# A change to a kernel

A Trainium2 kernel in raw Bass. Each change is traced through the code before it is run; then its result is given, and at the end why.

## The inputs

From the reference program:

~~~python
kernel_name = 'mk_xattn_ffn_d1_seqx_r4_61b588'
~~~

The reference program's inputs, by name, type and shape:

~~~text
x: float32 [4, 1024, 256]
ctx_1024: float32 [4, 77, 256]
fside_Bx16_0: float32 [4, 16]
L0_xattn_ln1_w: float32 [256]
L0_xattn_ln1_b: float32 [256]
L0_xattn_ln2_w: float32 [256]
L0_xattn_ln2_b: float32 [256]
L0_xattn_Wq: float32 [256, 1024]
L0_xattn_Wkv: float32 [256, 2048]
L0_xattn_Wout: float32 [1024, 256]
L0_ffn_Wr: float32 [256, 9]
L0_ffn_Wg: float32 [9, 256, 704]
L0_ffn_Wu: float32 [9, 256, 704]
L0_ffn_Wd: float32 [9, 704, 256]
~~~

## The kernel

This version passes the check below. Parts that the changes do not touch are left out, as marked.

~~~python
import math
from contextlib import ExitStack
import concourse.bass as bass
from concourse import mybir
F32 = mybir.dt.float32
F32R = mybir.dt.float32r
F16 = mybir.dt.float16
I32 = mybir.dt.int32
U32 = mybir.dt.uint32
ALU = mybir.AluOpType
ACT = mybir.ActivationFunctionType
AX_X = mybir.AxisListType.X
P = 128
B, S, D = 4, 1024, 256
M, H, DH = 77, 16, 64
INNER = H * DH
E, FI = 9, 704
KT = D // P
T = B * S // P
TB = S // P
HK = H * M
EX = E + 1
HKE = HK + EX
DE = D + EX
KC = (HK + P - 1) // P
KLAST = HK - (KC - 1) * P
PAIRS = H // 2
BM = B * M
CR = (BM + P - 1) // P
EPS = 1e-5
QK_SCALE = float(DH) ** -0.5
BATCH_ROWS = [[(max(r * P, b * M) - r * P, min(r * P + P, b * M + M) - r * P, b)
               for b in range(B) if max(r * P, b * M) < min(r * P + P, b * M + M)] for r in range(CR)]
BATCH_PARTS = [[(i0, i1, b) for r0, r1, b in rows for i0, i1 in ((r0, r1 - (r1 - r0) % 16), (r1 - (r1 - r0) % 16, r1)) if i0 < i1]
# ... lines 35 to 45 stand in the diff
HEADS_IN_BANK = 512 // M
SCORE_BANKS = [(h, min(h + HEADS_IN_BANK, H)) for h in range(0, H, HEADS_IN_BANK)]
PT_GROUPS = [(c, min(c + 4, KC)) for c in range(0, KC, 4)]
NG = len(PT_GROUPS)
W = 256
WB = W // P
# ... lines 52 to 63 left out
GATE, TOKEN = D, D + 1
ROW = D + 2
FC = (FI + P - 1) // P
# ... lines 67 to 72 left out
PIECES = [(n * FI, (n + 1) * FI) for n in range(2 * KT)] + [(GUCOLS, WCOLS - D), (WCOLS - D, WCOLS)]
# ... lines 74 to 78 left out
for pair in range(NP):
    TILES.append((WB, pair))
    if pair in SINGLES_AFTER:
        TILES.append((1, SINGLES_AFTER.index(pair)))
# ... lines 83 to 89 left out
def half_of(t):
    return 0 if t < EARLY else t % 2
def gate_pieces_to(t):
# ... lines 93 to 99 stand in the diff
        def sem(name):
            return ctx.enter_context(nc.semaphore(name))
        def sb(name, shape, dt=F32, on=ctx):
            return on.enter_context(nc.sbuf_tensor(name, shape, dt))
        banks = ctx.enter_context(nc.psum_tensor("banks", [P, 8, 512], F32))
        bank = [banks[:, i, :] for i in range(8)]
# ... lines 106 to 110 left out
        res1 = sb("res1", [P, WB, D], F32, late)
        late.close()
        xs = sb("xs", [P, T * D])
        wout_from = T * D - PAIRS * DE
        wout_sb = xs[:, wout_from:].rearrange("p (c n) -> p c n", c=PAIRS)
        v_from = wout_from - PAIRS * BM
        v_whole = xs[:, v_from:v_from + PAIRS * P * (CR - 1)].rearrange("p (r c n) -> p r c n", r=CR - 1, c=PAIRS)
        v_last = xs[:, v_from + PAIRS * P * (CR - 1):wout_from].rearrange("p (c n) -> p c n", c=PAIRS)
        v_t = [v_whole[:, r] for r in range(CR - 1)] + [v_last]
        ident = sb("ident", [P, P])
        ones = sb("ones", [P, P])
        before = sb("before", [P, P], F16)
        ones_h = sb("ones_h", [P, P], F16)
        blank = sb("blank", [P, WB, ROW])
# ... lines 125 to 136 left out
        wr_sb = sb("wr_sb", [P, KT, EX])
        wr_sum = sb("wr_sum", [P, EX])
# ... lines 139 to 172 left out
        zn = [sb(f"zn{i}", [P, D], F32, att) for i in range(2)]
# ... lines 174 to 177 left out
        x_odd = sb("x_odd", [P, T], F32, att)
        x_off = sb("x_off", [P, T], F32, att)
        x_rstd = sb("x_rstd", [P, T], F32, att)
# ... lines 181 to 190 stand in the diff
        prep = ExitStack()
        wq_head = sb("wq_head", [P, PAIRS, 2, D], F32, prep)
        k_head = sb("k_head", [P, PAIRS, 2, BM], F32, prep)
        early = ExitStack()
        wkv_sb = sb("wkv_sb", [P, KT, 2 * INNER], F32, early)
# ... lines 196 to 206 stand in the diff
        early.close()
        val_st = [sb(f"val_st{i}", [P, STORE_HEADS, DE], F32, prep) for i in range(STORE_BUFFERS)]
        prep.close()
# ... lines 210 to 212 left out
        late_f = sb("late_f", [P, 2, KC, DE], F32, whole)
        whole.close()
        valmat_hi = sb("valmat_hi", [P, 2, KC, DE], F32R, att)
        whole = ExitStack()
        valmat_f = sb("valmat_f", [P, 2, KC, DE], F32, whole)
        whole.close()
        valmat_lo = sb("valmat_lo", [P, 2, KC, DE], F32R, att)
# ... lines 220 to 302 left out
        wq_loaded = sem("wq_loaded")
        wout_loaded = sem("wout_loaded")
        wout_turned_loaded = sem("wout_turned_loaded")
        wr_cols_hi = sem("wr_cols_hi")
        wr_cols_split = sem("wr_cols_split")
        small_loaded = sem("small_loaded")
        consts_zero = sem("consts_zero")
        consts_made = sem("consts_made")
# ... lines 311 to 317 stand in the diff
        x_lack_made = sem("x_lack_made")
# ... lines 319 to 324 stand in the diff
        val_moved = [sem(f"val_moved{i}") for i in range(2)]
        mat_made = sem("mat_made")
        mat_hi = sem("mat_hi")
# ... lines 328 to 396 left out
        gu_done = sem("gu_done")
        silu_done = sem("silu_done")
        hid_ready = sem("hid_ready")
# ... lines 400 to 407 stand in the diff
        SOON_STORES = STORES // CR * (CR - 1)
        SOON_VALS = SOON_STORES * STORE_PAIRS
        MATS = H * KT
# ... lines 411 to 427 left out
        def prep_bank(n):
            return bank[n % 4]
# ... lines 430 to 445 left out
        VAL_CHUNKS = [(0, 3), (3, 6), (6, KC - 1), (KC - 1, KC)]
        def val_chunk(vals, b, g):
            c0, c1 = VAL_CHUNKS[g]
# ... lines 449 to 451 left out
        def turned_chunks(c0, c1):
            return [(P, c0, c1)]
        def turned_bank(t, g, rows, m0, m1):
            return banks[0:rows, 3 + (t * NG + g) % 2, m0 * P:m1 * P].rearrange("p (c n) -> p c n", n=P)
        def val_banks(m):
            first = 2 * (m % 2) if m < SOON_VALS else 3 + 3 * (m % 2)
            return banks[:, first:first + 2, 0:DE]
        def late_vals(s):
            return range(SOON_VALS + s * LATE_VALS, min(SOON_VALS + (s + 1) * LATE_VALS, VALS))
        def result_bank(t, a):
            if t == NT - 1 and a:
                return bank[7 - t % 2][:, 0:D]
            return bank[6 + t % 2][:, a * D:(a + 1) * D]
        block = ctx.enter_context(nc.Block())
        @block.sync
        def _(sp):
            rows = ctx_rows.rearrange("b k d -> (b k) d")
# ... lines 469 to 482 stand in the diff
            def load_x(i):
                t0, t1 = X_PARTS[i]
                sp.dma_start(xs[:, t0 * D:t1 * D].rearrange("p (t d) -> p t d", d=D),
# ... lines 486 to 501 left out
            def store_sums(t0, t1, stored=sums_stored):
                sp.wait_ge(att_added, t1)
                sp.dma_start(out[t0 * P:t1 * P, :].rearrange("(t p) d -> p t d", p=P),
                             xs[:, t0 * D:t1 * D].rearrange("p (t d) -> p t d", d=D)).then_inc(stored, 16)
# ... lines 506 to 521 left out
            for i in range(SPARE // W):
                at = E * REGION + i * W
                sp.dma_start(expert_in[at:at + W, :].rearrange("(a p) d -> p a d", p=P), blank[:]).then_inc(spare_stored, 16)
            sp.dma_start(out[B * S:, :].rearrange("(a p) d -> p a d", p=P), blank[:, :, 0:D]).then_inc(sums_stored, 16)
# ... lines 526 to 533 left out
            def load_gate_up(e, to, loaded, needed=None):
                gate, up = (w[bass.ds(e, 1), :, :].rearrange("a (k p) f -> p (a k) f", p=P) for w in (wg, wu))
                to = gate_up_of(to)
                sp.dma_start(to[:, :, 0:FI], gate, cond=needed).then_inc(loaded, 16)
                sp.dma_start(to[:, :, FI:FI + FHALF], up[:, :, FULL:FI], cond=needed).then_inc(loaded, 16)
                sp.dma_start(to[:, :, FI + FHALF:GU], up[:, :, 0:FULL], cond=needed).then_inc(loaded, 16)
            def load_down(e, to, loaded, needed=None):
                rows = wd[bass.ds(e, 1), :, :].rearrange("a f n -> (a f) n")
                to = down_of(to)
                sp.dma_start(to[:, 0:FC - 1, :], rows[0:FULL, :].rearrange("(c p) n -> p c n", p=P), cond=needed).then_inc(loaded, 16)
                for n in range(2):
                    sp.dma_start(to[n * FHALF:(n + 1) * FHALF, FC - 1, :], rows[FULL:FI, :], cond=needed).then_inc(loaded, 16)
# ... lines 546 to 562 left out
            def load_pair_gate_up(pair):
                e, to, needed = pair_place(pair)
                load_gate_up(e, to, wgu_loaded[pair % WEIGHT_SLOTS], needed)
            def load_pair_down(pair):
                e, to, needed = pair_place(pair)
# ... lines 568 to 644 left out
        def _(pool):
            nc.gpsimd.memset(ident[:], 0.0).then_inc(consts_zero, 1)
            nc.gpsimd.memset(ones[:], 1.0).then_inc(consts_zero, 1)
            nc.gpsimd.memset(minus_half[:], -0.5).then_inc(consts_zero, 1)
            nc.gpsimd.memset(eps[:], EPS).then_inc(consts_zero, 1)
            nc.gpsimd.memset(blank[:], 0.0).then_inc(consts_zero, 1)
            nc.gpsimd.memset(wr_sb[:, :, E:], 0.0).then_inc(consts_zero, 1)
            nc.gpsimd.memset(euler[:], math.e).then_inc(consts_zero, 1)
            pool.wait_ge(consts_zero, 7)
            nc.gpsimd.affine_select(out=ident[:], in_=ident[:], compare_op=ALU.not_equal, fill=1.0, base=0,
                                    pattern=[[-1, P]], channel_multiplier=1).then_inc(consts_made, 1)
            nc.gpsimd.affine_select(out=before_f, in_=ones[:], compare_op=ALU.is_gt, fill=0.0, base=0,
                                    pattern=[[1, P]], channel_multiplier=-1).then_inc(consts_made, 1)
            for to, step, n in ((expert_ids, 1, E), (region_start, REGION, E), (picks_sum, REGION // P, E), (tile_ids, 1, NP)):
                nc.gpsimd.iota(to[:], pattern=[[step, n]], base=0, channel_multiplier=0,
# ... lines 660 to 664 left out
            for to, first in ((tile_steps, 0), (half_steps, P)):
                nc.gpsimd.iota(to[:], pattern=[[W, MAX_TILES]], base=first, channel_multiplier=0,
                               allow_small_or_imprecise_dtypes=True).then_inc(consts_made, 1)
            for to, first, n in ((token_ids[:], 0, T), (blank[:, :, TOKEN], B * S, WB)):
                nc.gpsimd.iota(to, pattern=[[P, n]], base=first, channel_multiplier=1,
                               allow_small_or_imprecise_dtypes=True).then_inc(blank_made, 1)
            pool.wait_ge(consts_made, 2)
            nc.gpsimd.tensor_copy(before[:], before_f).then_inc(consts_made, 1)
# ... lines 673 to 678 stand in the diff
                own = slice(b * TB, (b + 1) * TB)
                done = b * X_CHAIN
                mean, odd, var = (z[:, own] for z in (x_mean, x_odd, x_var))
                pool.wait_ge(x_counted, b + 1)
                nc.gpsimd.tensor_tensor(odd, x_stats[:, own, 4], x_stats[:, own, 1], ALU.subtract).then_inc(x_chain, 1)
                nc.gpsimd.tensor_tensor(var, x_stats[:, own, 2], x_stats[:, own, 5], ALU.add).then_inc(x_chain, 1)
                nc.gpsimd.tensor_tensor(mean, x_stats[:, own, 1], x_stats[:, own, 4], ALU.add).then_inc(x_chain, 1)
                pool.wait_ge(x_chain, done + 2)
                nc.gpsimd.tensor_tensor(odd, odd, odd, ALU.mult).then_inc(x_chain, 1)
                nc.gpsimd.tensor_scalar(var, var, 4.0 / D, None, ALU.mult).then_inc(x_chain, 1)
                pool.wait_ge(x_chain, done + 5)
                nc.gpsimd.tensor_tensor(var, var, odd, ALU.add).then_inc(x_chain, 1)
            def x_root(b, part):
# ... lines 692 to 694 left out
                nc.gpsimd.tensor_scalar(x_var[:, cols], x_var[:, cols], (1.0 + EPS) / 4, EPS * EPS, ALU.mult, ALU.add).then_inc(x_chain, 1)
                pool.wait_ge(x_chain, done + 1)
                nc.gpsimd.tensor_tensor(x_rstd[:, cols], x_var[:, cols], minus_half[:, 0:TB // 2], ALU.pow).then_inc(x_chain, 1)
            def x_offset(b):
# ... lines 699 to 705 left out
                nc.gpsimd.tensor_scalar(off, off, -0.5, 1.0, ALU.mult, ALU.add).then_inc(x_off_made, 1)
                nc.gpsimd.tensor_scalar(mean, mean, 0.5, None, ALU.mult).then_inc(x_chain, 1)
            def x_lacks(b):
                own = slice(b * TB, (b + 1) * TB)
                pool.wait_ge(x_chain, b * X_CHAIN + X_CHAIN)
                nc.gpsimd.tensor_tensor(x_mean[:, own], x_dev[:, own], x_mean[:, own], ALU.subtract).then_inc(x_lack_begun, 1)
                if not b:
                    pool.wait_ge(prep_moved, PREP)
                pool.wait_ge(x_lack_begun, b + 1)
                nc.gpsimd.tensor_tensor(x_lack[:, own, :], x_mean[:, own].unsqueeze(2).to_broadcast([P, TB, E]),
                                        wr_sum[:, 0:E].unsqueeze(1).to_broadcast([P, TB, E]), ALU.mult).then_inc(x_lack_made, 1)
# ... lines 717 to 726 left out
            def second_row(t, c):
                row = xn[c % 4]
                nc.gpsimd.tensor_copy(row[:, 1, 0:D], row[:, 0, 0:D]).then_inc(rows_made, 1)
                nc.gpsimd.tensor_copy(row[:, :, TOKEN], token_ids[:, bass.ds(t, 1)].to_broadcast([P, 2])).then_inc(rows_made, 1)
# ... lines 731 to 742 left out
            def gate_sum(t, c):
                pool.wait_ge(gap_exp_done, t + 1)
                nc.gpsimd.tensor_tensor(gate_den[c % 2][:], gap_exp[c % 2][:], ones[:, 0:1], ALU.add).then_inc(gate_den_made, 1)
# ... lines 746 to 752 left out
            def y_root(t):
                pool.wait_ge(y_stats_made, t + 1)
                nc.gpsimd.tensor_tensor(y_var[:], y_mv[:, 1:2], eps[:], ALU.add).then_inc(y_var_made, 1)
# ... lines 756 to 810 left out
            def add_results(t):
                i = t % 2
                for a in range(TILES[t][0]):
                    pool.wait_ge(res_ready, BLOCKS_TO[t] + a + 1)
                    nc.gpsimd.indirect_dma_start(out, bass.IndirectOffsetOnAxis(ap=tok_id[:, t % NOTES, a:a + 1], axis=0),
                                                 res[i][:, a, :], None, compute_op=ALU.add).then_inc(added, 16)
# ... lines 817 to 825 left out
        def _(act):
            def round_kv(pieces):
                for i in pieces:
                    act.wait_ge(wkv_loaded[i], 16)
                    nc.scalar.activation(wkv_hi[:, :, KV_PIECES[i]], wkv_sb[:, :, KV_PIECES[i]], ACT.Copy).then_inc(wkv_hi_made, 1)
            act.wait_ge(consts_zero, 7)
            nc.scalar.activation(wq_head[:].rearrange("p c i n -> p (c i) n"),
                                 ones[:, 0:1].unsqueeze(1).to_broadcast([P, H, D]), ACT.Copy, scale=1.0 / D).then_inc(halves_filled, 1)
# ... lines 834 to 836 left out
            nc.scalar.activation(c_t[:, 0, :], prep_bank(0)[:, 0:BM], ACT.Identity,
                                 bias=ln_cols[:, 1, 0:1], scale=ln_cols[:, 0, 0:1]).then_inc(act_turned, 1)
            act.wait_ge(act_turned, 1)
            nc.scalar.activation(c_parts[0][:, 0, :], c_t[:, 0, :], ACT.Copy).then_inc(ctx_hi, 1)
# ... lines 841 to 860 stand in the diff
                                               wr_sb[:, k, :].unsqueeze(1).to_broadcast([P, B, EX]), ACT.Copy)
                ins.then_inc(wr_cols_hi, 1)
            def val_move(m):
# ... lines 864 to 868 left out
                nc.scalar.activation(staging(n)[0:rows, 2 * c:2 * c + 2, :], val_banks(m)[0:rows], ACT.Copy).then_inc(val_moved[m % 2], 1)
            def normed_plus_one(t, i):
                act.wait_ge(x_off_made, t // TB + 1)
                nc.scalar.activation(zn[i][:], xs[:, t * D:(t + 1) * D], ACT.Identity,
                                     bias=x_off[:, t:t + 1], scale=x_rstd[:, t:t + 1]).then_inc(zn_ready, 1)
            def turn_move(s, c):
                act.wait_ge(turn_done, s + 2)
                nc.scalar.activation(zn_t[(c + 1) % 2][0][:], bank[5][:, 0:KT * P].rearrange("p (k n) -> p k n", n=P),
                                     ACT.Copy).then_inc(turn_moved, 1)
            for m in range(MATS):
# ... lines 879 to 883 left out
                nc.scalar.activation(keymat[0][:, :, at:at + M], mat_bank(m)[:, 0:BM].rearrange("p (b k) -> p b k", b=B),
                                     ACT.Copy).then_inc(mat_hi, 1)
# ... lines 886 to 893 left out
            def softmax_exp(t, c, i):
                act.wait_ge(row_min_made, t * len(SCORE_BANKS) + i + 1)
                h0, h1 = SCORE_BANKS[i]
                for h in range(h0, h1):
                    ins = nc.scalar.activation(prob[c % 2][:, h * M:(h + 1) * M], bank[i][:, (h - h0) * M:(h - h0 + 1) * M],
                                               ACT.Exp, bias=row_min[c % 2][:, h:h + 1], scale=-1.0,
                                               accum_out=row_sum[c % 2][:, h:h + 1])
                ins.then_inc(exp_done, 1)
            def val_round(b, g):
                act.wait_ge(valmat_loaded, (b + 1) * VAL_LOAD)
                nc.scalar.activation(val_chunk(valmat_hi, b, g), val_chunk(valmat_f, b, g), ACT.Copy).then_inc(valmat_hi_made, 1)
            def prob_round(t, c, g):
                act.wait_ge(prob_turned, t * NG + (g + 1))
                c0, c1 = PT_GROUPS[g]
                for rows, m0, m1 in turned_chunks(c0, c1):
                    ins = nc.scalar.activation(prob_t[c % 2][0][0:rows, m0:m1, :],
                                               turned_bank(c, g, rows, m0 - c0, m1 - c0), ACT.Copy)
                ins.then_inc(prob_moved, 1)
# ... lines 912 to 964 left out
            def early_round(u):
# ... lines 966 to 968 left out
                for c0, c1 in UNIT_COLS[u]:
                    ins = nc.scalar.activation(hi[:, :, c0:c1], src[:, :, c0:c1], ACT.Copy)
# ... lines 971 to 1074 left out
        def _(pe):
            def fill(n):
                if n >= 4:
                    pe.wait_ge(prep_moved, n - 3)
                return prep_bank(n)
            def idle(n):
# ... lines 1081 to 1088 stand in the diff
            for k in range(KT):
                for r in range(CR):
                    rows = context_rows(r)
                    mm = nc.tensor.transpose(bank[k][:, r * P:r * P + rows], c_sb[0:rows, r, k * P:(k + 1) * P],
                                             ident[0:rows, 0:rows])
                mm.then_inc(ctx_made, 1)
            idle(IDLE[1])
            pe.wait_ge(ctx_split, KT)
            def turned_kv(to, c):
                for k in range(KT):
                    mm = product(to[:, 0:BM], [w[:, k, c * P:(c + 1) * P] for w in (wkv_hi, wkv_lo)],
                                 [x[:, k, :] for x in c_parts], k == 0, k == KT - 1)
                return mm
            def turned_keys(c):
                pe.wait_ge(wkv_split, 1 if c < PAIRS // 2 else 3)
                if c >= 4:
                    pe.wait_ge(keys_moved, c - 3)
                turned_kv(bank[4 + c % 4], c).then_inc(keys_made, 1)
            def turned_values(c):
                pe.wait_ge(wkv_split, 2 if c < PAIRS // 2 else 4)
                turned_kv(fill(PREP_V + c), PAIRS + c).then_inc(prep_made, 1)
            for c in range(4):
                turned_keys(c)
            for c in range(4):
                turned_values(c)
# ... lines 1114 to 1136 stand in the diff
                group, r = store_place(n)
# ... lines 1138 to 1144 stand in the diff
                    half = slice(i * DH, (i + 1) * DH)
                    mm = nc.tensor.matmul(val_banks(m)[0:rows, i, :], v_t[r][half, c, :], wout_sb[half, c, :],
                                          start=True, stop=True)
                mm.then_inc(val_made, 1)
            def turn(s, c):
                if c >= 0:
                    pe.wait_ge(turn_moved, s + 1)
                    pe.wait_ge(zn_split, s + 1)
                pe.wait_ge(zn_ready, s + 2)
# ... lines 1154 to 1162 stand in the diff
                    for moved in val_moved:
                        pe.wait_ge(moved, SOON_VALS // 2)
                if m >= 4:
                    pe.wait_ge(mat_lo, m - 3)
                nc.tensor.matmul(mat_bank(m)[:, 0:BM], wq_head[:, h // 2, h % 2, k * P:(k + 1) * P], k_head[:, h // 2, h % 2, :],
# ... lines 1168 to 1171 left out
            def scores(s, c, i):
                h0, h1 = SCORE_BANKS[i]
                cols = (h1 - h0) * M + (EX if h1 == H else 0)
                for k in range(KT):
                    at = k * HKE + h0 * M
                    mm = product(bank[i][:, 0:cols], [z[:, k, :] for z in zn_t[c % 2]],
                                 [z[:, s // TB, at:at + cols] for z in keymat], k == 0, k == KT - 1)
                return mm
            def turn_probs(t, c, g):
                c0, c1 = PT_GROUPS[g]
                if c * NG + g >= 2:
                    pe.wait_ge(prob_split, t * NG + (g - 1))
                for m in range(c0, c1):
                    n = P if m < KC - 1 else KLAST
                    mm = nc.tensor.transpose(bank[3 + (c * NG + g) % 2][0:n, (m - c0) * P:(m - c0 + 1) * P],
                                             prob[c % 2][:, m * P:m * P + n], ident[:])
                mm.then_inc(prob_turned, 1)
            def tok_turn(t):
# ... lines 1190 to 1195 left out
                for k in range(KT):
                    for a in range(blocks):
                        mm = nc.tensor.transpose(turned_tokens(t)[:, k, a * P:(a + 1) * P], tok[i][:, a, k * P:(k + 1) * P], ident[:])
                mm.then_inc(tok_turned, 1)
# ... lines 1200 to 1207 left out
            def gate_up(t, u, between=None):
# ... lines 1209 to 1213 left out
                for f in range(2 * u, 2 * u + 2):
# ... lines 1215 to 1217 left out
                    for at, col in starts:
                        for k in range(KT):
                            mm = product(unit_banks(t, u)[:, f % 2, at:at + W], [x[:, k, col:col + P] for x in w],
                                         [x[:, k, :] for x in tok_t[i]], k == 0, k == KT - 1)
                mm.then_inc(gu_done, 1)
            def attend(t, c, g):
                pe.wait_ge(prob_split, t * NG + (g + 1))
                half = t // TB % 2
                for m in range(*PT_GROUPS[g]):
                    n = P if m < KC - 1 else KLAST
                    mm = product(bank[6][:, 0:DE], [p[0:n, m, :] for p in prob_t[c % 2]],
                                 [v[0:n, half, m, :] for v in (valmat_hi, valmat_lo)], m == 0, m == KC - 1)
                return mm
            def ranks(t):
                pe.wait_ge(picks_ready, t + 1)
                nc.tensor.matmul(bank[7][:, 16:16 + E], before[:], picks[:], start=True, stop=False)
                mm = nc.tensor.matmul(bank[7][:, 16:16 + E], ones_h[:], picks_sum[:], start=False, stop=True)
                if t == T - 1:
                    nc.tensor.matmul(bank[7][:, 32:32 + E], ones_h[:], picks[:], start=True, stop=False)
                    mm = nc.tensor.matmul(bank[7][:, 32:32 + E], ones_h[:], picks_sum[:], start=False, stop=True)
                mm.then_inc(ranks_done, 1)
            def step(s, c):
# ... lines 1240 to 1272 left out
                if has(s, 2):
                    if c > 2:
                        pe.wait_ge(att_added, s - 2)
                    for g in range(NG):
                        if (s - 2) % TB == 0:
                            pe.wait_ge(valmat_split, (s - 2) // TB * len(VAL_CHUNKS) + 2 + g)
                        mm = attend(s - 2, c - 2, g)
# ... lines 1280 to 1289 left out
            def single_gate_up(t):
# ... lines 1291 to 1294 left out
                for n in range(3):
# ... lines 1296 to 1298 left out
                    to = unit_banks(t, n // 2)[:, n % 2, 0:cols.stop - cols.start]
                    for k in range(KT):
                        mm = product(to, [tokens_t(t, part)[:, k, :] for part in range(2)], [x[:, k, cols] for x in w], k == 0, k == KT - 1)
                    if n:
                        mm.then_inc(gu_done, 1)
            def hid_turn(t):
                whole, fifth, half = turned_hid(t)
                pe.wait_ge(hid_made, UNITS_TO[t] + 2)
                for c in range(FC - 2):
                    mm = nc.tensor.transpose(whole[:, c, :], single_hid[:, c * P:(c + 1) * P], ident[:])
                mm.then_inc(hid_turned, 1)
                nc.tensor.transpose(fifth, single_hid[:, FULL - P:FULL], ident[:])
                nc.tensor.transpose(half, single_hid[:, FULL:FI], ident[:]).then_inc(hid_turned, 1)
            def down(t):
# ... lines 1313 to 1323 left out
                to = [result_bank(t, a) for a in range(blocks)]
# ... lines 1325 to 1328 left out
                def last_inner(a):
                    for x in w:
                        mm = nc.tensor.matmul(to[a], h[a][0][:, FC - 1, :], x[:, FC - 1, :], start=False, stop=x is w[1])
# ... lines 1332 to 1341 left out
                for a in range(blocks):
                    inner(a, 0, FC - 1)
                    mm = last_inner(a)
                mm.then_inc(down_done, 1)
# ... lines 1346 to 1373 left out
        def _(dve):
            def settle():
                dve.drain()
# ... lines 1377 to 1382 left out
            for r in range(CR):
                rows = context_rows(r)
                nc.vector.bn_aggr(c_mv[0:rows, r, :], c_stats[0:rows, r, :])
# ... lines 1386 to 1392 stand in the diff
                rows = context_rows(r)
                ins = nc.vector.tensor_scalar(c_sb[0:rows, r, :], c_sb[0:rows, r, :], c_mv[0:rows, r, 0:1], c_rstd[0:rows, r:r + 1],
                                              ALU.subtract, ALU.mult)
            ins.then_inc(ctx_normed, 1)
            def rest_kv(pieces):
                for i in pieces:
                    cols = KV_PIECES[i]
                    dve.wait_ge(wkv_hi_made, i + 1)
                    nc.vector.tensor_tensor(wkv_lo[:, :, cols], wkv_sb[:, :, cols], wkv_hi[:, :, cols].bitcast(F32),
                                            ALU.subtract).then_inc(wkv_split, 1)
            rest_kv(range(1))
            dve.wait_ge(ctx_made, 2)
            nc.vector.tensor_scalar(c_t[:, 1, :], prep_bank(1)[:, 0:BM], ln_cols[:, 0, 1:2], ln_cols[:, 1, 1:2],
                                    ALU.mult, ALU.add).then_inc(dve_turned, 1)
            for k in range(KT):
                dve.wait_ge(ctx_hi, k + 1)
                nc.vector.tensor_tensor(c_parts[1][:, k, :], c_t[:, k, :], c_parts[0][:, k, :].bitcast(F32),
                                        ALU.subtract).then_inc(ctx_split, 1)
# ... lines 1411 to 1433 stand in the diff
                    other = slice((1 - i) * DH, (2 - i) * DH)
                    keys = bank[4 + c % 4][own, 0:BM].rearrange("p (b k) -> p b k", b=B)
                    for rows, by in ((own, side_scale), (other, side_shift)):
                        ins = nc.vector.tensor_tensor(k_head[rows, c, i, :].rearrange("p (b k) -> p b k", b=B), keys,
                                                      by[own, :, 2 * c + i].unsqueeze(2).to_broadcast([DH, B, M]), ALU.mult)
                ins.then_inc(keys_moved, 1)
            def mat_rest(m):
# ... lines 1441 to 1445 left out
                nc.vector.tensor_tensor(lo, src, hi.bitcast(F32), ALU.subtract).then_inc(mat_lo, 1)
            def token_stats(t0, t1):
                for t in range(t0, t1):
                    dve.wait_ge(x_loaded[next(i for i, part in enumerate(X_PARTS) if t < part[1])], 16)
                    ins = nc.vector.bn_stats(x_stats[:, t, :], xs[:, t * D:(t + 1) * D])
                if t1 % TB == 0:
                    ins.then_inc(x_counted, 1)
# ... lines 1453 to 1469 left out
            def zn_rest(s, c):
                dve.wait_ge(turn_moved, s + 2)
                to = zn_t[(c + 1) % 2]
                nc.vector.tensor_tensor(to[1][:], bank[5][:, 0:KT * P].rearrange("p (k n) -> p k n", n=P), to[0][:].bitcast(F32),
                                        ALU.subtract).then_inc(zn_split, 1)
            for m in range(X_OFF_AT, MATS):
                if m == X_OFF_AT:
                    dve.wait_ge(wr_cols_hi, 1)
                    for k in range(KT):
                        hi, lo = (z[:, :, k * HKE + HK:(k + 1) * HKE] for z in keymat)
                        ins = nc.vector.tensor_tensor(lo, wr_sb[:, k, :].unsqueeze(1).to_broadcast([P, B, EX]), hi.bitcast(F32),
                                                      ALU.subtract)
                    ins.then_inc(wr_cols_split, 1)
# ... lines 1483 to 1485 left out
            def val_rest(b, g):
                dve.wait_ge(valmat_hi_made, b * len(VAL_CHUNKS) + g + 1)
                nc.vector.tensor_tensor(val_chunk(valmat_lo, b, g), val_chunk(valmat_f, b, g), val_chunk(valmat_hi, b, g).bitcast(F32),
                                        ALU.subtract).then_inc(valmat_split, 1)
            def prob_rest(t, c, g):
                c0, c1 = PT_GROUPS[g]
                dve.wait_ge(prob_moved, t * NG + (g + 1))
                for rows, m0, m1 in turned_chunks(c0, c1):
                    hi, lo = (p[0:rows, m0:m1, :] for p in prob_t[c % 2])
                    ins = nc.vector.tensor_tensor(lo, turned_bank(c, g, rows, m0 - c0, m1 - c0), hi.bitcast(F32), ALU.subtract)
                ins.then_inc(prob_split, 1)
# ... lines 1497 to 1504 left out
            def normalise(t, c):
# ... lines 1506 to 1508 left out
                nc.vector.tensor_scalar(xn[c % 4][:, 0, 0:D], xs[:, bass.ds(t * D, D)], y_mv[:, 0:1], y_rstd[:],
                                        ALU.subtract, ALU.mult).then_inc(xn_ready, 1)
# ... lines 1511 to 1714 left out
            def early_rest(u):
                dve.wait_ge(early_hi, u + 1)
                hi, lo, src = (gate_up_of(w) for w in (wgt_hi[0], wgt_lo[0], spare_wgt))
                for c0, c1 in UNIT_COLS[u]:
                    ins = nc.vector.tensor_tensor(lo[:, :, c0:c1], src[:, :, c0:c1], hi[:, :, c0:c1].bitcast(F32), ALU.subtract)
# ... lines 1720 to 1874 left out
_INS = ["x", "ctx_1024", "fside_Bx16_0", "L0_xattn_ln1_w", "L0_xattn_ln1_b", "L0_xattn_ln2_w", "L0_xattn_ln2_b",
        "L0_xattn_Wq", "L0_xattn_Wkv", "L0_xattn_Wout", "L0_ffn_Wr", "L0_ffn_Wg", "L0_ffn_Wu", "L0_ffn_Wd"]
def kernel(**inputs):
    import numpy as np
    import concourse.bacc as bacc
    from concourse.bass_utils import run_bass_kernel_spmd
    nc = bacc.Bacc("TRN2", target_bir_lowering=False, num_devices=1)
    arrays, args = {}, []
    for name in _INS:
        a = np.ascontiguousarray(inputs[name])
        arrays[f"in_{name}"] = a
        args.append(nc.dram_tensor(f"in_{name}", a.shape, mybir.dt.from_np(a.dtype), kind="ExternalInput").ap())
# ... lines 1887 to 1892 stand in the diff
    return r.results[0]["result"][:B * S].reshape(B, S, D)
~~~

## The check

Each version is built for the chip and then run in the instruction-level simulator with its race detector on. The run must end, and the outputs must be finite and agree with the reference within bounds. A version can fail by a data race, a semaphore race, a deadlock, NaN or inf, wrong values, a read of memory that it has not written, or a refusal by the build. The simulator fills memory that was never written with NaN and refuses most reads of bytes that still belong to an earlier tile. The race detector takes semaphore waits and drains, with what follows from them, as order. Queue order serves between TensorE's matmuls and transposes, except in the row-tile case below; on another engine it does not order a compute instruction's write after an earlier compute instruction's read, whatever the distance. It also counts as data races, when nothing orders them, two engines on one PSUM bank and 32-partition quadrant, reads included; two matmuls from different row tiles of one tiling mode into one bank and quadrant; and two Pool instructions in which different Q7 cores both read or both write the same 16 partitions, the cores being counted from each operand's start partition. A wait on an engine's compute instruction covers its earlier compute instructions. Most reads of SBUF or PSUM bytes last written under another tensor's name are refused, padding included.

## Change 1, to the kernel above

~~~diff
--- before.py
+++ after.py
@@ -35,11 +35,12 @@
                for rows in BATCH_ROWS]
 KV_PIECES = [slice(n * INNER + i * INNER // 2, n * INNER + (i + 1) * INNER // 2) for i in range(2) for n in range(2)]
 X_PARTS = [(0, TB), (TB, TB + 6), (TB + 6, 2 * TB), (2 * TB, 3 * TB), (3 * TB, T)]
+WQ_PARTS = [(0, PAIRS // 2), (PAIRS // 2, PAIRS)]
+CONST_AT = (3, 5)
 STATS_DONE = 4
 VALS_FROM = 4
 STORE_HEADS = 4
 STORE_BUFFERS = 4
-MIX_AT = 4
 LATE_VALS = 4
 IDLE = (24, 28)
 POOL_GAPS = 2
@@ -93,7 +94,7 @@
     return (t - EARLY) * 2 * KT
 def down_pieces_to(t):
     return (t - EARLY) * (len(PIECES) - 2 * KT)
-def program(nc, x, ctx_rows, fside, ln1_w, ln1_b, ln2_w, ln2_b, wq, wkv, wout, wr, wg, wu, wd, wout_turned, out):
+def program(nc, x, ctx_rows, fside, ln1_w, ln1_b, ln2_w, ln2_b, wq, wkv, wout, wr, wg, wu, wd, wout_turned, wq_turned, out):
     valmat_dram = nc.dram_tensor("valmat_dram", (B, H, M, DE), F32).ap()
     expert_in = nc.dram_tensor("expert_in", (ROWS, ROW), F32).ap()
     with ExitStack() as ctx:
@@ -181,10 +182,12 @@
         prep = ExitStack()
         wkv_hi = sb("wkv_hi", [P, KT, 2 * INNER], F32R, prep)
         wkv_lo = sb("wkv_lo", [P, KT, 2 * INNER], F32R, prep)
-        wq_sb = sb("wq_sb", [P, KT, INNER], F32, prep)
+        wq_sb = sb("wq_sb", [P, PAIRS, D], F32, prep)
+        wq_gap = sb("wq_gap", [P, PAIRS, D], F32, prep)
+        ln2_rows = sb("ln2_rows", [P, 2, D], F32, prep)
+        wq_const = sb("wq_const", [P, PAIRS], F32, prep)
         c_sb = sb("c_sb", [P, CR, D], F32, prep)
         c_t = sb("c_t", [P, KT, BM], F32, prep)
-        mix = sb("mix", [P, KT, D], F32, prep)
         wout_t = sb("wout_t", [P, KT, INNER], F32, prep)
         prep.close()
         keymat = [sb(f"keymat_{n}", [P, B, KT * HKE], F32R, att) for n in ("hi", "lo")]
@@ -196,11 +199,10 @@
         c_stats = sb("c_stats", [P, CR, 6], F32, early)
         c_mv = sb("c_mv", [P, CR, 2], F32, early)
         c_rstd = sb("c_rstd", [P, CR], F32, early)
-        ln_rows = sb("ln_rows", [4 * KT, P], F32, early)
+        ln_rows = sb("ln_rows", [2 * KT, P], F32, early)
         side_row = sb("side_row", [1, B * H], F32, early)
         c_parts = [sb(f"c_{n}", [P, KT, BM], F32R, early) for n in ("hi", "lo")]
-        ln_cols = sb("ln_cols", [P, 4, KT], F32, early)
-        q_mix = sb("q_mix", [P, KT], F32, early)
+        ln_cols = sb("ln_cols", [P, 2, KT], F32, early)
         side = sb("side", [P, B, H], F32, early)
         side_scale = sb("side_scale", [P, B, H], F32, early)
         side_shift = sb("side_shift", [P, B, H], F32, early)
@@ -311,7 +313,12 @@
         ctx_stats = sem("ctx_stats")
         ctx_rstd = sem("ctx_rstd")
         ctx_normed = sem("ctx_normed")
-        mix_made = sem("mix_made")
+        ln2_loaded = sem("ln2_loaded")
+        ln2_gap_made = sem("ln2_gap_made")
+        wq_gap_made = sem("wq_gap_made")
+        wq_scaled = sem("wq_scaled")
+        wq_const_made = sem("wq_const_made")
+        router_made = sem("router_made")
         x_counted = sem("x_counted")
         x_chain = sem("x_chain")
         x_lack_begun = sem("x_lack_begun")
@@ -319,6 +326,7 @@
         halves_filled = sem("halves_filled")
         prep_made = sem("prep_made")
         prep_moved = sem("prep_moved")
+        heads_made = sem("heads_made")
         keys_made = sem("keys_made")
         keys_moved = sem("keys_moved")
         val_made = sem("val_made")
@@ -400,8 +408,8 @@
         down_done = sem("down_done")
         res_ready = sem("res_ready")
         PREP_V = 0
-        PREP_WQ = PREP_V + PAIRS
-        PREP = PREP_WQ + PAIRS
+        PREP = PREP_V + PAIRS + 1
+        router_bank = bank[(PREP - 1) % 4]
         STORE_PAIRS = STORE_HEADS // 2
         STORES = H // STORE_HEADS * CR
         VALS = STORES * STORE_PAIRS
@@ -469,14 +477,16 @@
             whole = (CR - 1) * P
             sp.dma_start(c_sb[:, 0:CR - 1, :], rows[0:whole].rearrange("(r p) d -> p r d", p=P)).then_inc(ctx_loaded, 16)
             sp.dma_start(c_sb[0:BM - whole, CR - 1, :], rows[whole:]).then_inc(ctx_loaded, 16)
-            for i, v in enumerate((ln1_w, ln1_b, ln2_w, ln2_b)):
+            for i, v in enumerate((ln1_w, ln1_b)):
                 sp.dma_start(ln_rows[i * KT:(i + 1) * KT, :], v.rearrange("(k p) -> k p", p=P)).then_inc(small_loaded, 16)
             sp.dma_start(side_row[:], fside.rearrange("b h -> (b h)").unsqueeze(0)).then_inc(small_loaded, 16)
             for i, cols in enumerate(KV_PIECES):
                 sp.dma_start(wkv_sb[:, :, cols], wkv.rearrange("(k p) n -> p k n", p=P)[:, :, cols]
                              ).then_inc(wkv_loaded[i], 16)
+            for i, v in enumerate((ln2_w, ln2_b)):
+                sp.dma_start(ln2_rows[:, i, :], v.unsqueeze(0).to_broadcast([P, D])).then_inc(ln2_loaded, 16)
             sp.dma_start(wr_sb[:, :, 0:E], wr.rearrange("(k p) e -> p k e", p=P)).then_inc(wr_loaded, 16)
-            sp.dma_start(wq_sb[:], wq.rearrange("(k p) n -> p k n", p=P)).then_inc(wq_loaded, 16)
+            sp.dma_start(wq_sb[:], wq_turned).then_inc(wq_loaded, 16)
             sp.dma_start(wout_t[:], wout_turned.rearrange("(k p) c -> p k c", p=P)).then_inc(wout_turned_loaded, 16)
             sp.dma_start(wout_sb[:, :, 0:D], wout.rearrange("(c p) n -> p c n", p=P)).then_inc(wout_loaded, 16)
             tokens = x.rearrange("b (t p) d -> p (b t) d", p=P)
@@ -673,6 +683,17 @@
             nc.gpsimd.tensor_copy(ones_h[:], ones[:]).then_inc(consts_made, 1)
             pool.wait_ge(ctx_stats, 1)
             nc.gpsimd.tensor_tensor(c_rstd[:], c_rstd[:], minus_half[:, 0:CR], ALU.pow).then_inc(ctx_rstd, 1)
+            pool.wait_ge(ln2_loaded, 32)
+            nc.gpsimd.tensor_tensor(ln2_rows[:, 1, :], ln2_rows[:, 1, :], ln2_rows[:, 0, :], ALU.subtract).then_inc(ln2_gap_made, 1)
+            pool.wait_ge(wq_loaded, 16)
+            pool.wait_ge(ln2_gap_made, 1)
+            for c0, c1 in WQ_PARTS:
+                nc.gpsimd.tensor_tensor(wq_gap[:, c0:c1, :], wq_sb[:, c0:c1, :],
+                                        ln2_rows[:, 1, :].unsqueeze(1).to_broadcast([P, c1 - c0, D]), ALU.mult).then_inc(wq_gap_made, 1)
+            pool.wait_ge(wq_gap_made, len(WQ_PARTS))
+            for c0, c1 in WQ_PARTS:
+                nc.gpsimd.tensor_tensor(wq_sb[:, c0:c1, :], wq_sb[:, c0:c1, :],
+                                        ln2_rows[:, 0, :].unsqueeze(1).to_broadcast([P, c1 - c0, D]), ALU.mult).then_inc(wq_scaled, 1)
             pool.wait_ge(consts_made, 10)
             X_CHAIN = 13
             def x_variance(b):
@@ -841,20 +862,37 @@
             act.wait_ge(dve_turned, 1)
             nc.scalar.activation(c_parts[0][:, 1, :], c_t[:, 1, :], ACT.Copy).then_inc(ctx_hi, 1)
             round_kv(range(1, len(KV_PIECES)))
-            for c in range(PAIRS):
+            def move_values(c):
                 act.wait_ge(prep_made, PREP_V + c + 1)
                 src = prep_bank(PREP_V + c)
                 nc.scalar.activation(v_whole[:, :, c, :], src[:, 0:(CR - 1) * P].rearrange("p (r n) -> p r n", n=P), ACT.Copy)
                 nc.scalar.activation(v_last[:, c, :], src[:, (CR - 1) * P:BM], ACT.Copy).then_inc(prep_moved, 1)
-            act.wait_ge(halves_filled, 1)
-            for c in range(PAIRS):
-                act.wait_ge(prep_made, PREP_WQ + c + 1)
+            def query_consts(g):
+                act.wait_ge(wq_gap_made, g + 1)
+                for c in range(*WQ_PARTS[g]):
+                    ins = nc.scalar.activation(wq_gap[:, c, :], wq_gap[:, c, :], ACT.Copy, scale=1.0 / D, accum_out=wq_const[:, c:c + 1])
+                ins.then_inc(wq_const_made, 1)
+            def query_head(c):
+                g = next(i for i, (c0, c1) in enumerate(WQ_PARTS) if c < c1)
+                act.wait_ge(wq_scaled, g + 1)
+                act.wait_ge(wq_const_made, g + 1)
                 for i in range(2):
                     rows = slice(i * DH, (i + 1) * DH)
-                    nc.scalar.activation(wq_head[rows, c, i, :], prep_bank(PREP_WQ + c)[rows, 0:D], ACT.Copy)
-                if not c:
-                    nc.scalar.activation(wr_sum[:], prep_bank(PREP_WQ)[:, DE:DE + EX], ACT.Copy)
-                nc.scalar.activation(wout_sb[:, c, D:], prep_bank(PREP_WQ + c)[:, D:DE], ACT.Copy).then_inc(prep_moved, 1)
+                    ins = nc.scalar.activation(wq_head[rows, c, i, :], wq_sb[rows, c, :], ACT.Identity, bias=wq_const[rows, c:c + 1])
+                ins.then_inc(heads_made, 1)
+            for c in range(PAIRS):
+                move_values(c)
+                if c in CONST_AT:
+                    query_consts(CONST_AT.index(c))
+            act.wait_ge(halves_filled, 1)
+            for c in range(PAIRS // 2):
+                query_head(c)
+            act.wait_ge(router_made, 1)
+            nc.scalar.activation(wr_sum[:], router_bank[:, PAIRS * EX:(PAIRS + 1) * EX], ACT.Copy)
+            nc.scalar.activation(wout_sb[:, :, D:], router_bank[:, 0:PAIRS * EX].rearrange("p (c e) -> p c e", e=EX), ACT.Copy
+                                 ).then_inc(prep_moved, 1)
+            for c in range(PAIRS // 2, PAIRS):
+                query_head(c)
             def round_router():
                 for k in range(KT):
                     ins = nc.scalar.activation(keymat[0][:, :, k * HKE + HK:(k + 1) * HKE],
@@ -1081,8 +1119,8 @@
                 for _ in range(n):
                     nc.tensor.matmul(bank[3][:, 0:P], ones_h[:], before[:], start=True, stop=True)
             pe.wait_ge(consts_made, 10)
-            pe.wait_ge(small_loaded, 80)
-            nc.tensor.transpose(bank[2][:, 0:4 * KT], ln_rows[:], ident[0:4 * KT, 0:4 * KT])
+            pe.wait_ge(small_loaded, 48)
+            nc.tensor.transpose(bank[2][:, 0:2 * KT], ln_rows[:], ident[0:2 * KT, 0:2 * KT])
             nc.tensor.matmul(bank[2][:, P:P + B * H], ones[0:1, :], side_row[:], start=True, stop=True).then_inc(small_turned, 1)
             idle(IDLE[0])
             pe.wait_ge(ctx_normed, 1)
@@ -1114,23 +1152,16 @@
             for c in range(4, PAIRS):
                 turned_keys(c)
                 turned_values(c)
-            pe.wait_ge(mix_made, 1)
-            pe.wait_ge(wq_loaded, 16)
             pe.wait_ge(wr_loaded, 16)
+            pe.wait_ge(wout_turned_loaded, 16)
+            to = fill(PREP - 1)
             for c in range(PAIRS):
-                to = fill(PREP_WQ + c)
                 for k in range(KT):
-                    nc.tensor.matmul(to[:, 0:D], wq_sb[:, k, c * P:(c + 1) * P], mix[:, k, :],
+                    nc.tensor.matmul(to[:, c * EX:(c + 1) * EX], wout_t[:, k, c * P:(c + 1) * P], wr_sb[:, k, :],
                                      start=k == 0, stop=k == KT - 1)
-                if not c:
-                    pe.wait_ge(wout_turned_loaded, 16)
-                    for k in range(KT):
-                        nc.tensor.matmul(to[:, DE:DE + EX], ones[:], wr_sb[:, k, :], start=k == 0, stop=k == KT - 1)
-                for k in range(KT):
-                    mm = nc.tensor.matmul(to[:, D:DE], wout_t[:, k, c * P:(c + 1) * P], wr_sb[:, k, :],
-                                          start=k == 0, stop=k == KT - 1)
-                mm.then_inc(prep_made, 1)
-            pe.wait_ge(keys_moved, PAIRS)
+            for k in range(KT):
+                mm = nc.tensor.matmul(to[:, PAIRS * EX:(PAIRS + 1) * EX], ones[:], wr_sb[:, k, :], start=k == 0, stop=k == KT - 1)
+            mm.then_inc(router_made, 1)
             pe.wait_ge(wout_loaded, 16)
             def val(m):
                 n, c = val_place(m)
@@ -1138,7 +1169,7 @@
                 rows = context_rows(r)
                 c += group * STORE_PAIRS
                 if m < 2:
-                    pe.wait_ge(prep_moved, PREP - 2 + 2 * m)
+                    pe.wait_ge(prep_moved, PREP)
                 else:
                     pe.wait_ge(val_moved[m % 2], (m - 2) // 2 + 1)
                 for i in range(2):
@@ -1154,9 +1185,12 @@
                 for k in range(KT):
                     mm = nc.tensor.transpose(bank[5][:, k * P:(k + 1) * P], zn[(c + 1) % 2][:, k * P:(k + 1) * P], ident[:])
                 mm.then_inc(turn_done, 1)
-            pe.wait_ge(prep_moved, PREP_WQ + 1)
             for m in range(MATS):
                 h, k = key_place(m)
+                if m < 4:
+                    pe.wait_ge(keys_moved, PAIRS - 3 + m)
+                if m % 4 == 0:
+                    pe.wait_ge(heads_made, m // 4 + 1)
                 if m == TURN_AT:
                     pe.wait_ge(mat_lo, TURN_AT - 3)
                     turn(-1, -1)
@@ -1386,7 +1420,7 @@
             settle()
             nc.vector.tensor_scalar(c_rstd[:], c_mv[:, :, 1], EPS, None, ALU.add).then_inc(ctx_stats, 1)
             dve.wait_ge(small_turned, 1)
-            nc.vector.tensor_copy(ln_cols[:].rearrange("p i k -> p (i k)"), bank[2][:, 0:4 * KT])
+            nc.vector.tensor_copy(ln_cols[:].rearrange("p i k -> p (i k)"), bank[2][:, 0:2 * KT])
             nc.vector.tensor_copy(side[:].rearrange("p b h -> p (b h)"), bank[2][:, P:P + B * H]).then_inc(small_made, 1)
             dve.wait_ge(ctx_rstd, 1)
             for r in range(CR):
@@ -1411,23 +1445,10 @@
             rest_kv(range(1, len(KV_PIECES)))
             dve.wait_ge(consts_zero, 6)
             dve.wait_ge(consts_made, 1)
-            nc.vector.tensor_tensor(q_mix[:], ln_cols[:, 3, :], ln_cols[:, 2, :], ALU.subtract)
             nc.vector.tensor_scalar(side_scale[:], side[:], 1.0, -QK_SCALE, ALU.add, ALU.mult)
             nc.vector.tensor_scalar(side_shift[:], side[:], -QK_SCALE, None, ALU.mult)
             settle()
-            nc.vector.tensor_scalar(q_mix[:], q_mix[:], 1.0 / D, None, ALU.mult)
-            settle()
-            def mix_queries():
-                for k in range(KT):
-                    nc.vector.tensor_scalar(mix[:, k, :], blank[:, 0, 0:D], q_mix[:, k:k + 1], None, ALU.add)
-                settle()
-                for k in range(KT):
-                    ins = nc.vector.tensor_scalar(mix[:, k, k * P:(k + 1) * P], ident[:], ln_cols[:, 2, k:k + 1], q_mix[:, k:k + 1],
-                                                  ALU.mult, ALU.add)
-                ins.then_inc(mix_made, 1)
             for c in range(PAIRS):
-                if c == MIX_AT:
-                    mix_queries()
                 dve.wait_ge(keys_made, c + 1)
                 for i in range(2):
                     own = slice(i * DH, (i + 1) * DH)
@@ -1887,6 +1908,9 @@
     a = np.ascontiguousarray(inputs["L0_xattn_Wout"].T)
     arrays["in_wout_turned"] = a
     args.append(nc.dram_tensor("in_wout_turned", a.shape, mybir.dt.from_np(a.dtype), kind="ExternalInput").ap())
+    a = np.ascontiguousarray(inputs["L0_xattn_Wq"].T.reshape(PAIRS, P, D).transpose(1, 0, 2))
+    arrays["in_wq_turned"] = a
+    args.append(nc.dram_tensor("in_wq_turned", a.shape, mybir.dt.from_np(a.dtype), kind="ExternalInput").ap())
     args.append(nc.dram_tensor("result", (B * S + W, D), F32, kind="ExternalOutput").ap())
     program(nc, *args)
     r = run_bass_kernel_spmd(nc, [arrays], core_ids=[0])
~~~

### Trace

1. Hunks in order.
- Constants: adds `WQ_PARTS = [(0,4),(4,8)]` and `CONST_AT = (3, 5)`, drops `MIX_AT`. The signature gains `wq_turned`.
- SBUF `prep`: `wq_sb` becomes [P,8,256]; `wq_gap`, `ln2_rows`, `wq_const` are added; `mix` goes. `early`: `ln_rows` and `ln_cols` halve, `q_mix` goes.
- Semaphores: `mix_made` goes; seven are added, `heads_made` and `router_made` among them. `PREP` becomes 9 and `router_bank` is bank 0.
- Sync: LN2 rows are broadcast, `wq_turned` is loaded.
- Pool: `wq_gap`, then `wq_sb` scaled in place.
- ACT: `move_values`, `query_consts`, `query_head`, one router move.
- PE: `small_loaded` 48, one router product, new waits in `val` and the `MATS` loop.
- DVE: two-vector `ln_cols`, mixing removed.
- Host: `in_wq_turned`.

2. Algebra. The old product gave, for query column q and input n, `ln2_w[n]*Wq[n,q] + sum_d Wq[d,q]*(b-w)[d]/D`. The host array gives `wq_sb[p,c,d] = Wq[d, c*128+p]`. Pool forms gap = Wq*(b-w), ACT sums it with `scale=1.0 / D`, and the head is Wq*w plus that bias. The accumulator adds results after the scale, as the Trainium skill's activation-table page has it (the fp32 results are summed along the free dim). The values agree.

3. Pool chain. `ln2_loaded` 32 is two DMAs. The in-place subtract is followed by `ln2_gap_made` 1 before its use. `wq_gap_made` reaches 2 before any `wq_sb` overwrite, so the reads of both parts precede the scaled writes. All operands start at partition 0 and lie in SBUF.

4. ACT constants. `query_consts(0)` after c=3 waits `wq_gap_made` 1, and `query_consts(1)` after c=5 waits 2. `query_head` waits `wq_scaled` g+1 and `wq_const_made` g+1, which order the Pool write and ACT's own accumulator write before the bias read. `halves_filled` orders the fill of `wq_head` before the half writes.

5. Banks. `fill(8)` waits `prep_moved` 5, so values c=4 has left bank 0. The router uses columns 0 to 89: eight closed groups of ten, then ten sums. `val(0)` and `val(1)` use banks 0-1 and 2-3 and wait `prep_moved` 9, the router move, which follows all eight value moves. That wait covers `v_t` and `wout_sb[:, :, D:]` too. `PREP` still covers `wr_sum` in `x_lacks`.

6. Removed waits. The `mix_made` chain goes with its buffer. Small DMAs are now three, 48. The old `keys_moved, PAIRS` before `val` becomes 5,6,7,8 at m=0..3; keys banks are 4+c%4, so c=4..7 are released one by one, which fits if `mat_bank` (lines 430 to 445 left out) is 4+m%4. `wr_sb`'s zero columns are covered by PE's `consts_made` 10.

7. Deadlock? Pool needs only DMAs and constants before `wq_scaled`. PE waits on value moves, and ACT waits on Pool only after moves 3 and 5. `router_made` needs `prep_moved` 5, which ACT gives before any head. No cycle appears.

8. Reuse of `prep` bytes. After `prep.close()`, `keymat_hi` is allocated at the same start. With HKE=1242 each keymat holds 4*2*1242*4 = 39744 bytes. In `prep`: `wkv_hi` 0-16384, `wkv_lo` 16384-32768, `wq_sb` 32768-40960, `wq_gap` to 49152, `ln2_rows` to 51200, `wq_const` to 51232, `c_sb` to 54304, `c_t` to 56768, `wout_t` to 64960. The region fits under the two keymats' 79488. But batch 3 of `keymat[0]`, bytes 29808-39744, lies over `wq_sb`. Formerly PE read `wq_sb`; now ACT reads it in `query_head`, and ACT also writes `keymat[0]`.

9. Which bytes do the early mats write? PE's wait `heads_made, m // 4 + 1` beside operand `h // 2` fits h in {0,1}, k in {0,1} for m=0..3. `at` = k*HKE + h*M. For k=0, h=0, batch 3 starts at 29808: `wkv_lo`. For k=1, h=0: 29808+4968 = 34776 to 35084, which is `wq_sb` offset 2008 to 2316, hence c=1 and c=2 (1024 bytes per c). For k=1, h=1: 35084 to 35392, c=2. These are written by ACT's `keymat[0][:, :, at:at + M]` activation.

10. Is that write ordered after `query_head(1)` and `query_head(2)`? Both sit on ACT, earlier in program order, but queue order does not order a compute instruction's write after an earlier compute instruction's read there in this check. `query_head` increments `heads_made`; ACT itself never waits on it in the printed lines. Through PE: before m=0, `pe.wait_ge(heads_made, 1)` covers only c=0. At m=1..3 `m % 4 == 0` is false, and `keys_moved` 6, 7, 8 comes from DVE, which waits on PE's `keys_made` and not on heads. `prep_moved` 5 in `fill` predates the heads. So a `mat_made` for m=1 carries ACT's progress only through head 0.

11. Could another chain close it? From m=4, `pe.wait_ge(mat_lo, m - 3)` brings DVE's `mat_lo` 1, which waits on `mat_hi` 1, an ACT instruction after all heads; everything from m=4 on is covered. `mat_lo` writes to `keymat[1]`, over `wq_sb`'s tail, `wq_gap` and `wq_const`, are likewise covered from m=0. `val(0)`'s `prep_moved` 9 would cover heads 0 to 3, but no `val` call precedes the mat of m=1. Lines 879 to 883 and 1168 to 1171 are left out; nothing printed orders m<4. The old code needed no such order on ACT, since PE's own `wq_sb` reads preceded `mat_made`.

12. Forecast. The products, banks and new semaphores hold. The gap is the WAR on one engine: `query_head` reading `wq_sb` at c=1 and 2, against the k=1 keymat write of m=1, with only `heads_made` 1 between them. It depends on no timing, since the detector asks for an order that the printed waits do not give. The forecast is a data race.

Verdict before the run: it fails with a data race (chance of passing: 22 in 100).

### Result

The version failed with a data race.

~~~text
RaceCondition: Single-core race (core 0)
WRITE(keymat_hi) without proper synchronization with prior op READ(wq_sb) which is Activation instruction #35, but this WRITE is only synchronized with Activation instructions through #34.
Prior Instruction I-6779 : ACT Activation wait:S[wq_const_made]>=1 out=[dt.float32@wq_head_set+512:[[4096, 64], [1, 256]]] in=[dt.float32@wq_sb_set+256:[[2048, 64], [1, 256]], dt.float32@wq_const_set+1:[[8, 64], [1, 1]], 1, 0] func=ActivationFunctionType.Identity 
Current Instruction I-6811 : ACT Activation wait:S[mat_made]>=2 out=[dt.float32r@keymat_hi_set+1242:[[9936, 128], [2484, 4], [1, 77]]] in=[dt.float32@banks_set+2560:[[4096, 128], [1, 308]], 0, 1, 0] func=ActivationFunctionType.Copy  update:S[mat_hi]++1
~~~

## Trying a fix

Steps 9 and 10 found this: Activation #35 is `query_head(1)`'s first `wq_sb` read; the write waiting `mat_made` 2 is m=1, k=1, covered only through #34, head 0. ACT needs its own `heads_made` wait for all `PAIRS` heads, which also guards `round_router`.

~~~diff
--- before.py
+++ after.py
@@ -894,4 +894,5 @@
             for c in range(PAIRS // 2, PAIRS):
                 query_head(c)
+            act.wait_ge(heads_made, PAIRS)
             def round_router():
                 for k in range(KT):
~~~

The eighth `heads_made` increment completes only with all head reads, so every later ACT write of `keymat[0]` is ordered after them. The heads wait on Pool, ACT and `router_made`, none of which needs a later ACT instruction, so no cycle arises. The count is exactly 8 and no space changes. The risk left is another race hidden by this one, likely in left-out loads or value moves that relied on removed waits. Chance of passing: 77 in 100.

The patched version passed the check.

The run bears out the cause: ordering ACT's later writes after all eight heads clears the race, and no second fault shows. The patched version was not run on a chip. The wait cures the fault and keeps the change. The try said that ACT needs its own wait for all `PAIRS` heads. That is more than the order asks: `keymat[0]` ends at `wq_sb` byte 6976, in c=6, so seven heads hold every read under it, and a wait for the heads on PE before m=1 would reach the reported write through `mat_made`. No run tested whether `round_router` needed guarding, and the printed lines cannot tell, as its call is left out.

## Why change 1 failed

The deciding rule is the check's: outside TensorE, queue order does not order a compute instruction's write after an earlier compute instruction's read, whatever the distance, so the ACT write needs a semaphore wait or a drain that orders it even after ACT's own reads; the order may also come through another engine. In the old kernel PE read `wq_sb`, and the ACT write waited on a later PE instruction.

On a chip, harm is unlikely: the PSUM page calls ScalarE's queue strict FIFO, and the printed lines put at least 16 ACT instructions between the two. Not run.

The trace in hindsight. Steps 8 to 10 decided it, and the message matches their bytes.

Step 7 is false in two clauses: "Pool needs only DMAs and constants before `wq_scaled`" overlooks `pool.wait_ge(ctx_stats, 1)`, from DVE. Its "ACT waits on Pool only after moves 3 and 5" overlooks `act.wait_ge(consts_zero, 7)`. Neither makes a cycle, and the patched version ended.

Steps 8 to 11 left out `round_router`, also an ACT write to `keymat[0]`; in batch 3 its k=0 columns fall on `wq_sb` bytes 1968 to 2008 (c=1) and its k=1 columns on bytes 6936 to 6976 (c=6). Where it is called is left out.

Step 6 guessed `mat_bank`, and step 9 which h and k fall to m=0..3. The message settles both for m=1: banks+2560 is bank 5, and +1242 is k=1, h=0. Step 11 rested on the left-out start of `mat_rest`.

To carry over. When a change moves the last read of a buffer to another engine, check every tensor later laid over its bytes. If the engine that now reads also writes there, both with compute instructions, and is not TensorE, this check wants a semaphore wait, direct or through another engine, or a drain that covers each of those reads.
